# Attention phase: output-weight split shared 3:1 between vector and gpsimd engines, weight and value loads interleaved with page loads

A Trainium2 kernel in raw Bass, reviewed for correctness before it was run.

## The reference

~~~python
import numpy as np
import jax
import jax.numpy as jnp
def _softmax(x, axis=-1):
    return jax.nn.softmax(x, axis=axis)
def _gelu(x):
    return jax.nn.gelu(x, approximate=True)
def _silu(x):
    return jax.nn.silu(x)
def _sigmoid(x):
    return jax.nn.sigmoid(x)
def _layernorm(x, axis=-1, eps=1e-05):
    m = jnp.mean(x, axis=axis, keepdims=True)
    v = jnp.var(x, axis=axis, keepdims=True)
    return (x - m) / jnp.sqrt(v + eps)
def _scatter_add(tgt, idx, src, axis=0):
    return tgt.at[idx].add(src)
def _segment_sum(src, seg, n):
    return jax.ops.segment_sum(src, seg, n)
kernel_name = 'mk_cond_resid_d2_seqx_r8_8d8e6d'
def setup_inputs(seed: int=0):
    np.random.seed(seed)
    _w = jnp.asarray
    def _rec_inputs():
        import jax
        import jax.numpy as jnp
        _rk = jax.random.key(seed)
        x = -7.109e-05 + 0.9999 * jax.random.normal(jax.random.fold_in(_rk, 1), (32, 32, 512), jnp.float32)
        _lenS = 32 - jax.random.randint(jax.random.fold_in(_rk, 7), (32,), 0, max(1, 32 // 4) + 1, jnp.int32)
        _lenS2 = 32 - jax.random.randint(jax.random.fold_in(_rk, 8), (32,), 0, max(1, 32 // 4) + 1, jnp.int32)
        itok_B_0_30 = jax.random.randint(jax.random.fold_in(_rk, 11), (32,), 0, 31, jnp.int32)
        itok_Bx16_0_63 = jax.random.randint(jax.random.fold_in(_rk, 12), (32, 16), 0, 64, jnp.int32)
        itok_B_207_1644 = jax.random.randint(jax.random.fold_in(_rk, 13), (32,), 207, 1645, jnp.int32)
        return (x, itok_B_0_30, itok_Bx16_0_63, itok_B_207_1644)
    x, itok_B_0_30, itok_Bx16_0_63, itok_B_207_1644 = _rec_inputs()
    def _L0_cond_setup():
        import jax, jax.numpy as jnp
        import numpy as np
        B, C, D, T, S = (64, 32, 32, 512, 32)
        key = jax.random.key(seed)
        k1, k2, k3 = jax.random.split(key, 3)
        x = jax.random.normal(k1, (B, C, T), dtype=jnp.float32)
        subjects = jax.random.randint(k2, (B,), 0, S, dtype=jnp.int64)
        weights = jax.random.normal(k3, (S, C, D), dtype=jnp.float32) * (1.0 / np.sqrt(C))
        return {'x': x, 'subjects': subjects, 'weights': weights}
    _L0_cond_all = _L0_cond_setup()
    _L0_cond_in = {k: v for k, v in _L0_cond_all.items() if k in ('weights',)}
    del _L0_cond_all
    def _L1_cond_setup():
        import jax, jax.numpy as jnp
        import numpy as np
        B, S, HID = (4, 128, 512)
        D, HQ, HK = (128, 32, 8)
        PAGES, PSIZE, NPP = (64, 32, 16)
        THETA = 10000.0
        EPS = 1e-06
        SCALE = 1.0 / float(np.sqrt(D))
        def _rmsnorm(t, w):
            var = jnp.mean(t * t, axis=-1, keepdims=True)
            return t * jax.lax.rsqrt(var + EPS) * w
        def _rope(t, pos):
            inv_freq = 1.0 / THETA ** (jnp.arange(0, D, 2, dtype=jnp.float32) / D)
            freqs = pos[..., None].astype(jnp.float32) * inv_freq
            cos = jnp.cos(freqs)[:, :, None, :]
            sin = jnp.sin(freqs)[:, :, None, :]
            t1, t2 = (t[..., :D // 2], t[..., D // 2:])
            return jnp.concatenate([t1 * cos - t2 * sin, t2 * cos + t1 * sin], axis=-1)
        key = jax.random.key(seed)
        ks = jax.random.split(key, 10)
        x = jax.random.normal(ks[0], (B, S, HID), jnp.float32)
        Wq = jax.random.normal(ks[1], (HQ * D, HID), jnp.float32) * 0.02
        Wk = jax.random.normal(ks[2], (HK * D, HID), jnp.float32) * 0.02
        Wv = jax.random.normal(ks[3], (HK * D, HID), jnp.float32) * 0.02
        Wo = jax.random.normal(ks[4], (HID, HQ * D), jnp.float32) * 0.02
        q_norm_w = jax.random.uniform(ks[5], (D,), jnp.float32)
        k_norm_w = jax.random.uniform(ks[6], (D,), jnp.float32)
        k_cache = jax.random.normal(ks[7], (PAGES, PSIZE, HK, D), jnp.float32)
        v_cache = jax.random.normal(ks[8], (PAGES, PSIZE, HK, D), jnp.float32)
        block_table = jnp.arange(B * NPP, dtype=jnp.int32).reshape(B, NPP)
        cache_seqlens = jax.random.randint(ks[9], (B,), 0, 475).astype(jnp.int32)
        return dict(x=x, Wq=Wq, Wk=Wk, Wv=Wv, Wo=Wo, q_norm_w=q_norm_w, k_norm_w=k_norm_w, k_cache=k_cache, v_cache=v_cache, block_table=block_table, cache_seqlens=cache_seqlens)
    _L1_cond_all = _L1_cond_setup()
    _L1_cond_in = {k: v for k, v in _L1_cond_all.items() if k in ('Wq', 'Wk', 'Wv', 'Wo', 'q_norm_w', 'k_norm_w', 'k_cache', 'v_cache')}
    del _L1_cond_all
    return {'x': x, 'itok_B_0_30': itok_B_0_30, 'itok_Bx16_0_63': itok_Bx16_0_63, 'itok_B_207_1644': itok_B_207_1644, 'L0_cond_weights': _L0_cond_in['weights'], 'L1_cond_Wq': _L1_cond_in['Wq'], 'L1_cond_Wk': _L1_cond_in['Wk'], 'L1_cond_Wv': _L1_cond_in['Wv'], 'L1_cond_Wo': _L1_cond_in['Wo'], 'L1_cond_q_norm_w': _L1_cond_in['q_norm_w'], 'L1_cond_k_norm_w': _L1_cond_in['k_norm_w'], 'L1_cond_k_cache': _L1_cond_in['k_cache'], 'L1_cond_v_cache': _L1_cond_in['v_cache']}
def reference(x, itok_B_0_30, itok_Bx16_0_63, itok_B_207_1644, L0_cond_weights, L1_cond_Wq, L1_cond_Wk, L1_cond_Wv, L1_cond_Wo, L1_cond_q_norm_w, L1_cond_k_norm_w, L1_cond_k_cache, L1_cond_v_cache):
    import jax
    import jax.numpy as jnp
    def _L0_cond_ref(x, subjects, weights):
        import jax, jax.numpy as jnp
        import numpy as np
        B, C, D, T, S = (64, 32, 32, 512, 32)
        w = weights[subjects]
        return jnp.einsum('bct,bcd->bdt', x, w)
    def _L1_cond_ref(x, Wq, Wk, Wv, Wo, q_norm_w, k_norm_w, k_cache, v_cache, block_table, cache_seqlens):
        import jax, jax.numpy as jnp
        import numpy as np
        B, S, HID = (4, 128, 512)
        D, HQ, HK = (128, 32, 8)
        PAGES, PSIZE, NPP = (64, 32, 16)
        THETA = 10000.0
        EPS = 1e-06
        SCALE = 1.0 / float(np.sqrt(D))
        def _rmsnorm(t, w):
            var = jnp.mean(t * t, axis=-1, keepdims=True)
            return t * jax.lax.rsqrt(var + EPS) * w
        def _rope(t, pos):
            inv_freq = 1.0 / THETA ** (jnp.arange(0, D, 2, dtype=jnp.float32) / D)
            freqs = pos[..., None].astype(jnp.float32) * inv_freq
            cos = jnp.cos(freqs)[:, :, None, :]
            sin = jnp.sin(freqs)[:, :, None, :]
            t1, t2 = (t[..., :D // 2], t[..., D // 2:])
            return jnp.concatenate([t1 * cos - t2 * sin, t2 * cos + t1 * sin], axis=-1)
        bsz, seqlen, _ = x.shape
        q = jnp.einsum('bsd,ed->bse', x, Wq).reshape(bsz, seqlen, HQ, D)
        k = jnp.einsum('bsd,ed->bse', x, Wk).reshape(bsz, seqlen, HK, D)
        v = jnp.einsum('bsd,ed->bse', x, Wv).reshape(bsz, seqlen, HK, D)
        q = _rmsnorm(q, q_norm_w)
        k = _rmsnorm(k, k_norm_w)
        pos = cache_seqlens[:, None] + jnp.arange(seqlen)[None, :]
        q = _rope(q, pos)
        k = _rope(k, pos)
        L = NPP * PSIZE
        kc = k_cache[block_table].reshape(bsz, L, HK, D)
        vc = v_cache[block_table].reshape(bsz, L, HK, D)
        k_all = jnp.concatenate([kc, k], axis=1)
        v_all = jnp.concatenate([vc, v], axis=1)
        valid_c = jnp.arange(L)[None, :] < cache_seqlens[:, None]
        valid = jnp.concatenate([valid_c, jnp.ones((bsz, seqlen), dtype=bool)], axis=1)
        rep = HQ // HK
        k_all = jnp.repeat(k_all, rep, axis=2)
        v_all = jnp.repeat(v_all, rep, axis=2)
        scores = jnp.einsum('bqhd,bkhd->bhqk', q, k_all) * SCALE
        scores = jnp.where(valid[:, None, None, :], scores, -1e+30)
        probs = jax.nn.softmax(scores, axis=-1)
        o = jnp.einsum('bhqk,bkhd->bqhd', probs, v_all)
        o = o.reshape(bsz, seqlen, HQ * D)
        return jnp.einsum('bse,de->bsd', o, Wo)
    x = x + _L0_cond_ref(x, itok_B_0_30, L0_cond_weights)
    x = x + _L1_cond_ref(x, L1_cond_Wq, L1_cond_Wk, L1_cond_Wv, L1_cond_Wo, L1_cond_q_norm_w, L1_cond_k_norm_w, L1_cond_k_cache, L1_cond_v_cache, itok_Bx16_0_63, itok_B_207_1644)
    return x
_drawn_inputs = setup_inputs
def setup_inputs(seed=0):
    import zlib
    import numpy as np
    out = dict(_drawn_inputs(seed))
    spreads = {}
    factors = {'L1_cond_Wk': 51.442,
     'L1_cond_Wv': 63.273,
     'L1_cond_q_norm_w': 3.514,
     'L1_cond_k_norm_w': 49.187,
     'L1_cond_k_cache': 8.0,
     'L1_cond_v_cache': 8.0}
    for name, (base, spread) in spreads.items():
        noise = np.random.default_rng([zlib.crc32(name.encode()), seed]).standard_normal(out[name].shape)
        drawn = base * np.exp(spread * noise) if base else spread * noise
        out[name] = jnp.asarray(drawn.astype(out[name].dtype))
    for name, factor in factors.items():
        out[name] = (out[name] * factor).astype(out[name].dtype)
    return out
~~~

## The kernel before

This version passed the check below.

Parts that the change does not touch are left out, as marked.

~~~python
from contextlib import ExitStack
import numpy as np
import concourse.bass as bass
from concourse import mybir
F32 = mybir.dt.float32
F32R = mybir.dt.float32r
F16 = mybir.dt.float16
I32 = mybir.dt.int32
ALU = mybir.AluOpType
ACT = mybir.ActivationFunctionType
SP_ENGINE = mybir.EngineType.SP
AX_X = mybir.AxisListType.X
P = 128
B, SEQ, HID = 32, 32, 512
D, HQ, HK = 128, 32, 8
PAGES, PSIZE, NPP = 64, 32, 16
L = NPP * PSIZE
KEYS = L + SEQ
EPS = 1e-6
SCALE = 1.0 / float(np.sqrt(D))
MASKED = 1e30
HALF_D = D // 2
MASK_W = SEQ + L + SEQ
GB = P // SEQ
NG = B // GB
KC = HID // P
CH = 512
HPC = CH // D
SCALE_BITS = 14
P_SCALE = 2.0**SCALE_BITS
FLOOR_QK, FLOOR_V = 1e-12, 1e-25
BIGGEST = 1e38
SPLIT = 2 * PSIZE
BLK = HPC * SPLIT
NHALF = HK // HPC
NCH = L // P
TWO_PI = 2.0 * np.pi
# ... lines 38 to 40 left out
ROUND_MAGIC = 1.5 * 2.0**23
PI_BELOW = 3.1415925
def words(tile):
    return tile[:].bitcast(F32)
def build(nc, x, seq_idx, table, seqlens, l0_w, wq, wk, wv, wo_t, qw, kw, k_cache, v_cache,
          ident_d, key_pos_d, inv_freq_d, tok_pos_d, block_mask_d, out):
    persist = ExitStack()
    NKCH = PAGES // GB
    ROWS2 = 2 * P
    NWV = HK * D // ROWS2
    NWO = HQ // 2
    NSCAN = 2 * NKCH + NWV + NWO
    NSUM = NSCAN + NG
    NTOP = 5
    QS, KS, VS, WS = 0, 1, 2, 3
    def allocate(stack):
        def sb(name, shape, dt=F32):
            return stack.enter_context(nc.sbuf_tensor(name, shape, dt))
        def psum(name, shape):
            return stack.enter_context(nc.psum_tensor(name, shape, F32))
        return sb, psum
    def sem(name):
        return persist.enter_context(nc.semaphore(name))
    k_pages_t = nc.dram_tensor("k_pages_t", (PAGES, D, NHALF * BLK), F16).ap()
    k_new_t = nc.dram_tensor("k_new_t", (B, D, NHALF * BLK), F16).ap()
    q_t = nc.dram_tensor("q_t", (B, D, HK * BLK), F16).ap()
    v_pages = nc.dram_tensor("v_pages", (PAGES * PSIZE, HK * 2 * D), F16).ap()
    v_new = nc.dram_tensor("v_new", (B, SEQ, HK, 2 * D), F16).ap()
    x0_d = nc.dram_tensor("x0_d", (NG, P, HID), F32).ap()
# ... lines 70 to 99 left out
    block_mask = sb("block_mask", [P, GB])
    page_of = sb("page_of", [P, B * NCH])
    subj_all = sb("subj_all", [P, B], I32)
    w_rows = sb("w_rows", [P, NG], I32)
# ... lines 104 to 114 left out
    NCN = 3
    c_nat = [sb(f"c_nat{i}", [P, HK * D]) for i in range(NCN)]
    c_stage = [sb(f"c_stage{i}", [P, 2 * HK * D], F16) for i in range(2)]
    x0 = sb("x0", [P, NG, HID])
    abs_sums = sb("abs_sums", [P, NSUM])
# ... lines 120 to 127 left out
    NPJ = 3
# ... lines 129 to 137 left out
    NST = 6
# ... lines 139 to 147 left out
    for i in range(2):
        kt.append(sb(f"kt{i}", [P, (NPP + 1) * NHALF * BLK], F16))
        qt.append(sb(f"qt{i}", [P, HK, BLK], F16))
    vs = [sb(f"vs{i}", [P, NCH, HK, 2, D], F16) for i in range(2)]
    mask = [sb(f"mask{i}", [P, MASK_W]) for i in range(2)]
    NPR = 6
# ... lines 154 to 157 left out
    NPT = 4
    pt_hi = [sb(f"pt_hi{i}", [P, NCH, P], F16) for i in range(NPT)]
    pt_lo = [sb(f"pt_lo{i}", [P, NCH, P], F16) for i in range(NPT)]
    ptn = [sb(f"ptn{i}", [4 * SEQ, 2, P], F16) for i in range(2)]
    wo_hi = sb("wo_hi", [P, HQ, HID], F16)
    wo_lo = sb("wo_lo", [P, HQ, HID], F16)
    ot_hi = sb("ot_hi", [P, HQ, GB, SEQ], F16)
    ot_lo = sb("ot_lo", [P, HQ, GB, SEQ], F16)
    result = [sb(f"result{i}", [P, HID]) for i in range(2)]
    NWS = 3
    wo_nat = [sb(f"wo_nat{i}", [P, HID]) for i in range(NWS)]
    y_part_sum = wo_nat[0]
    ps_s = psum("ps_s", [P, 3 * CH])
    NTB = 3
# ... lines 172 to 192 left out
    d_const2 = sem("d_const2")
    d_kt = [sem(f"d_kt{i}") for i in range(2)]
    d_qt = [sem(f"d_qt{i}") for i in range(2)]
    d_vs = [sem(f"d_vs{i}") for i in range(2)]
    d_vn = [sem(f"d_vn{i}") for i in range(2)]
    d_wo = [sem(f"d_wo{i}") for i in range(NWS)]
    d_res = [sem(f"d_res{i}") for i in range(2)]
    d_out = [sem(f"d_out{i}") for i in range(2)]
# ... lines 201 to 206 left out
    v_rec, p_norm = sem("v_rec"), sem("p_norm")
    a_wohi, v_wolo, p_wosc, p_wolo = sem("a_wohi"), sem("v_wolo"), sem("p_wosc"), sem("p_wolo")
    a_othi, v_otlo, t_y, v_y, v_res = sem("a_othi"), sem("v_otlo"), sem("t_y"), sem("v_y"), sem("v_res")
    chunks = [("q", wq, c) for c in range(HK)] + [("k", wk, 0), ("k", wk, 1), ("v", wv, 0), ("v", wv, 1)]
    units = [(c, g) for c in range(len(chunks)) for g in range(NG)]
    NU = len(units)
    NN = NG * (HK + NHALF)
# ... lines 214 to 222 left out
    PER_UNIT = {u: [] for u in range(NU)}
# ... lines 224 to 233 left out
    k_units = [u for u in range(K0, V0) for _ in range(1 + u % 2)]
    assert len(k_units) >= NKCH * NHALF
    for n in range(NKCH * NHALF):
        PER_UNIT[k_units[n]].append(("tr", "k", n // NHALF, n % NHALF))
    for n in range(NKCH):
        PER_UNIT[V0 + n * (V1 - V0) // NKCH].append(("vc", n))
    PREFETCH = NU - 10
    for u in range(NU):
# ... lines 242 to 251 left out
        c, g = units[u]
        if c + 1 < len(chunks) and g % 2 == 0:
            tasks.append(("tr", "w", c + 1, g // 2))
        tasks += [t for t in PER_UNIT[u] if t[0] == "tr"]
# ... lines 256 to 262 left out
    for t in tasks:
        if t[0] == "post" or t[:2] == ("tr", "k") or (t[:2] == ("tr", "w") and t[2] > 0):
            kept.append(t)
            in_banks = [n for n, k in enumerate(kept) if k[0] == "tr"]
            if len(in_banks) > 2:
                dve_tasks += kept[:in_banks[0] + 1]
                kept = kept[in_banks[0] + 1:]
        elif t[0] == "norm":
            dve_tasks += [t] + kept
            kept = []
        elif t[0] in ("normed", "add", "root") or (t[0] == "proj" and t[1] < NN):
            dve_tasks.append(t)
        else:
# ... lines 276 to 278 left out
    NHB = B * NHALF
    NP2 = B * HK
    AHEAD, BEHIND = 3, 2
    STEPS = NP2 + HPC + 4
    GSTEPS = GB * HK
    YPARTS = 4
    YHEADS = HQ // YPARTS
    NBG = GB * NHALF
    def at(i, place):
        n, rest = divmod(i - place, HPC)
        return n if rest == 0 and 0 <= n < NHB else None
    TN, TNE, OE = HPC - 1, HPC, HPC + 2
    tjobs = []
    for i in range(NP2):
        tjobs.append(("t", i))
        if at(i, TN) is not None:
            tjobs.append(("tn", at(i, TN)))
    tjob_no = {t: n for n, t in enumerate(tjobs)}
    def y_part(i):
        g, k = divmod(i - (GSTEPS + 2), GSTEPS)
        return (g, k) if 0 <= g < NG and k < YPARTS else None
    def y_out(i):
        g, rest = divmod(i - (GSTEPS + 2 + YPARTS), GSTEPS)
        return g if 0 <= g < NG and rest == 0 else None
    FIRST = (NPP // 2, NPP // 2 - 1)
    def score_cols(i):
        return (CH - SEQ * FIRST[0], CH + SEQ * (NPP + 1 - FIRST[0]))[i % 2]
    def mask_at(i):
        return SEQ * (1 - i % 2)
    def probs_of(i):
        return probs[:, (i % NPR) // 2, (i % 2) * KEYS:(i % 2 + 1) * KEYS]
    def col(tile, i):
        return tile[:, i % NPR:i % NPR + 1]
    def ot_of(tile, n):
        b, h = divmod(n, NHALF)
        hh = HQ // NHALF
        return tile[:, hh * h:hh * (h + 1), b % GB, :]
    def evacuated(eng, n):
        if n < 0:
            return
        kind, i = tjobs[n]
        if kind == "t":
            eng.wait_ge(v_tlo, i + 1)
        else:
            eng.wait_ge(v_tnlo, i + 1)
    def all_stored(eng):
        for i in range(NST):
            eng.wait_ge(d_st[i], 16 * (NU // NST))
        for i in range(2):
            eng.wait_ge(d_cst[i], 16 * NKCH)
    def k_staged(ch):
        return c_stage[ch % 2][:].rearrange("p (a h s f) -> p a h s f", a=GB, h=NHALF, s=2)
    def v_staged(ch):
        return c_stage[ch % 2][:].rearrange("p (j s d) -> p j s d", j=HK, s=2)
    with persist, nc.Block() as block:
        @block.sync
        def _(sp):
# ... lines 336 to 346 left out
            sp.dma_start(norm_k[:], kw.rearrange("(a d) -> a d", a=1).to_broadcast((P, D))).then_inc(d_const, 16)
            sp.dma_start(table_all[:], table.rearrange("(a b) n -> a (b n)", a=1).to_broadcast((P, B * NPP))
                         ).then_inc(d_const, 16)
            def load_w(c):
                kind, w, k = chunks[c]
                if c >= 2:
                    sp.wait_ge(t_tr, job_no[("w", c - 2, KC - 1)] + 1)
                src = w[k * CH:(k + 1) * CH, :].rearrange("(j p) h -> p j h", p=P)
                if kind == "k":
                    src = w.rearrange("(j e p) h -> e p j h", e=NHALF, p=P)[k]
                sp.dma_start(w_nat[c % 2][:], src).then_inc(d_w[c % 2], 16)
            def load_c(n):
                what, ch = passes[n]
                if what == "scan" and ch >= 2 * NKCH + NWV:
                    h0 = 2 * (ch - 2 * NKCH - NWV)
                    src = wo_t[:, h0:h0 + 2, :].rearrange("d j h -> d (j h)")
                elif what == "scan" and ch >= 2 * NKCH:
                    r0 = ROWS2 * (ch - 2 * NKCH)
                    src = wv[r0:r0 + ROWS2, :].rearrange("(p a) h -> p (a h)", a=2)
                else:
                    cache = v_cache if what == "v" or what == "scan" and ch >= NKCH else k_cache
                    ch %= NKCH
                    src = cache[GB * ch:GB * (ch + 1)].rearrange("a t h d -> (a t) (h d)")
                sp.dma_start(c_nat[n % NCN][:], src).then_inc(d_c[n % NCN], 16)
            def load_keys(b):
                s = b % 2
                if b >= 2:
                    sp.wait_ge(t_qk, HK * (b - 1))
                sp.dma_start(qt[s][:].rearrange("p j f -> p (j f)"), q_t[b]).then_inc(d_qt[s], 16)
                edge = kt[s][:].rearrange("p (a f) -> p a f", f=BLK)[:, 0:2 * NPP + 2:2 * NPP + 1, :]
                sp.dma_start(edge, k_new_t[b].rearrange("d (h f) -> d h f", h=NHALF)).then_inc(d_kt[s], 16)
                _, pages = nc.values_load_multi_w_load_instructions(
                    page_ids[0:1, b * NPP:(b + 1) * NPP], engines=[SP_ENGINE], min_val=0, max_val=PAGES - 1,
                    skip_runtime_bounds_check_because="page_ids is clamped to the pages on the vector engine")
                for pg, page in enumerate(pages):
                    to = BLK + pg * NHALF * BLK
                    sp.dma_start(kt[s][:, to:to + NHALF * BLK], k_pages_t[bass.ds(page, 1)].rearrange("a d f -> (a d) f")
                                 ).then_inc(d_kt[s], 16)
            def load_new_v(b):
                s = b % 2
                if b >= 2:
                    sp.wait_ge(t_pvn, NHALF * (b - 1))
                for j in range(4):
                    sp.dma_start(vn[s][SEQ * j:SEQ * (j + 1), :, j % 2],
                                 v_new[b].rearrange("t (m j) f -> j t m f", j=2)[j % 2]).then_inc(d_vn[s], 16)
            load_w(0)
            load_x(1)
            sp.wait_ge(d_gath, 16 * NG)
            load_w(1)
            sp.dma_start(key_pos[:], key_pos_d.to_broadcast((P, MASK_W))).then_inc(d_const2, 16)
            for n in range(NCN):
                load_c(n)
            for t in tasks:
                if t == ("proj", PREFETCH):
                    for i in range(NST):
                        sp.wait_ge(d_st[i], 16 * len(range(i, NN, NST)))
                    for i in range(2):
                        sp.wait_ge(d_cst[i], 16 * NKCH // 2)
                    sp.wait_ge(v_rope, 4)
                    sp.wait_ge(v_vrow, 1)
                    load_keys(0)
                if t[:2] == ("tr", "k") and t[3] == NHALF - 1:
                    ch = t[2]
                    sp.wait_ge(v_trlo, job_no[t[1:]] + 1)
# ... lines 411 to 426 left out
                if t[0] == "proj":
                    c, g = units[t[1]]
                    if g == 0 and c + 2 < len(chunks):
                        load_w(c + 2)
                if t[0] == "proj" and t[1] >= NN:
                    u = t[1]
                    c, g = units[u]
                    sp.wait_ge(v_proj, u + 1)
                    k = HPC * chunks[c][2]
                    sp.dma_start(v_new[GB * g:GB * (g + 1), :, k:k + HPC].rearrange("b t j f -> (b t) (j f)"),
                                 stage[u % NST][:]).then_inc(d_st[u % NST], 16)
                if t[0] == "post":
                    u = t[1]
                    c, g = units[u]
                    kind, _, k = chunks[c]
                    sp.wait_ge(v_rtlo, u + 1)
                    at_k = k if kind == "q" else NHALF - 1 - k
                    dst = (q_t if kind == "q" else k_new_t)[GB * g:GB * (g + 1), :, at_k * BLK:(at_k + 1) * BLK]
                    sp.dma_start(dst.rearrange("b d f -> d b f"), stage[u % NST][:].rearrange("p (b f) -> p b f", b=GB)
                                 ).then_inc(d_st[u % NST], 16)
            def load_wo(n):
                if n >= NWS:
                    sp.wait_ge(a_wohi, n - NWS + 1)
                    if (n - NWS) % 2 == 0:
                        sp.wait_ge(v_wolo, (n - NWS) // 2 + 1)
                    else:
                        sp.wait_ge(p_wolo, (n - NWS) // 2 + 1)
                sp.dma_start(wo_nat[n % NWS][:], wo_t[:, n, :]).then_inc(d_wo[n % NWS], 16)
            def load_residual(g):
                if g >= 2:
                    sp.wait_ge(d_out[g % 2], 16 * (g // 2))
                sp.dma_start(result[g % 2][:], x0_d[g]).then_inc(d_res[g % 2], 16)
            def store_out(g):
                sp.wait_ge(v_res, g + 1)
                sp.dma_start(out[GB * g:GB * (g + 1)].rearrange("b s t -> (b s) t"), result[g % 2][:]
                             ).then_inc(d_out[g % 2], 16)
            all_stored(sp)
            sp.wait_ge(p_zero, 2)
            sp.wait_ge(d_x0, 16)
            load_new_v(0)
            for n in range(NWS):
                load_wo(n)
            for b in range(B):
                if b + 1 < B:
                    load_keys(b + 1)
                    load_new_v(b + 1)
                if b < GB:
                    for n in range(NWS + HK * b, min(NWS + HK * (b + 1), HQ)):
                        load_wo(n)
                g, rest = divmod(b - 2, GB)
                if rest == 0:
                    if g >= 1:
                        store_out(g - 1)
                    load_residual(g)
            store_out(NG - 1)
            for i in range(2):
                sp.wait_ge(d_out[i], 16 * NG // 2)
        @block.gpsimd
        def _(pool):
            pool.wait_ge(v_rows, GB)
            for g in range(NG):
                pool.indirect_dma_start(w_gath[:, g, :], None, l0_w.rearrange("s c d -> (s c) d"),
                                        bass.IndirectOffsetOnAxis(ap=w_rows[:, g:g + 1], axis=0)
                                        ).then_inc(d_gath, 16)
            for i in range(2):
                pool.memset(vn[i][:], 0.0).then_inc(p_zero, 1)
            for t in tasks:
                if t[0] != "normed":
                    continue
                u = t[1]
                c, g = units[u]
                kind = chunks[c][0]
                pool.wait_ge(v_rope, 2 if kind == "q" else 4)
                pool.wait_ge(v_proj, u + 1)
                if u >= 2:
                    pool.wait_ge(v_roped, u - 1)
                s = u % 2
                a_tab = rope_a[kind][:, g:g + 1, :].to_broadcast((P, HPC, D))
                pool.tensor_tensor(rot_a[s][:], normed[s][:], a_tab, ALU.mult)
                for h in range(2):
                    b_tab = rope_b[kind][:, g:g + 1, h * HALF_D:(h + 1) * HALF_D].to_broadcast((P, HPC, HALF_D))
                    last = pool.tensor_tensor(rot_b[s][:, :, h * HALF_D:(h + 1) * HALF_D],
                                              normed[s][:, :, (1 - h) * HALF_D:(2 - h) * HALF_D], b_tab, ALU.mult)
                last.then_inc(p_rot, 1)
            def load_v(b):
                if b >= 2:
                    pool.wait_ge(t_pv, HK * (b - 1))
                for c in range(NCH):
                    pool.indirect_dma_start(vs[b % 2][:, c].rearrange("p j s d -> p (j s d)"), None, v_pages,
                                            bass.IndirectOffsetOnAxis(
                                                ap=v_row[:, b * NCH + c:b * NCH + c + 1], axis=0)
                                            ).then_inc(d_vs[b % 2], 16)
            for i in range(2):
                pool.wait_ge(d_cst[i], 16 * NKCH)
            pool.wait_ge(t_proj, NU)
            pool.wait_ge(v_rtlo, NN)
            load_v(0)
            def norm(i):
                pool.wait_ge(v_rec, i + 1)
                pool.tensor_scalar(probs_of(i), probs_of(i), col(recip, i), 1.0, ALU.mult, ALU.mult).then_inc(p_norm, 1)
            def wo_low(n):
                pool.wait_ge(a_wohi, n + 1)
                pool.tensor_scalar(wo_nat[n % NWS][:], wo_nat[n % NWS][:], scale[:, WS:WS + 1], 1.0, ALU.mult, ALU.mult
                                   ).then_inc(p_wosc, 1)
                pool.wait_ge(p_wosc, n // 2 + 1)
                pool.tensor_tensor(wo_lo[:, n, :], wo_nat[n % NWS][:], wo_hi[:, n, :], ALU.subtract).then_inc(p_wolo, 1)
            norm(0)
            norm(1)
            pool.wait_ge(d_kt[1], 16 * (NPP + 1))
            load_v(1)
            for i in range(NP2):
                if i + 2 < NP2:
                    norm(i + 2)
                if i < HQ and i % 2 == 1:
                    wo_low(i)
                b, rest = divmod(i - 2, HK)
                if rest == 0 and 2 <= b + 1 < B:
                    load_v(b + 1)
        @block.scalar
        def _(act):
            act.wait_ge(v_ang, 1)
            act.activation(sin_t[:], red_a[:], ACT.Sin)
            act.activation(cos_t[:], red_b[:], ACT.Sin).then_inc(a_sin, 1)
            act.wait_ge(d_const, 16 * 5)
            for i, w in enumerate((norm_q, norm_k)):
                act.activation(squares[i][:, 0, :], w[:], ACT.Abs, accum_out=norm_sums[:, i:i + 1]).then_inc(a_nsum, 1)
            for t in tasks:
                if t[0] == "tr":
                    n = job_no[t[1:]]
                    act.wait_ge(t_tr, n + 1)
                    src = ps_tr[n % 2][:]
                    if t[1] == "x":
                        act.activation(squares[t[2] % 2][:].rearrange("p h d -> p (h d)"), x0[:, t[2], :], ACT.Abs,
                                       accum_out=abs_sums[:, NSCAN + t[2]:NSCAN + t[2] + 1]).then_inc(a_xsum, 1)
                        act.activation(x0t_hi[:, :, t[2] * P:(t[2] + 1) * P],
                                       src.rearrange("p (k t) -> p k t", k=KC), ACT.Copy).then_inc(a_trhi, 1)
# ... lines 563 to 577 left out
                elif t[0] == "vc":
# ... lines 579 to 581 left out
                    act.wait_ge(d_cst[ch % 2], 16 * ((NKCH + ch) // 2))
                    act.activation(v_staged(ch)[:, :, 0, :], c_nat[n % NCN][:].rearrange("p (j d) -> p j d", j=HK),
                                   ACT.Copy, scale=scale[:, VS:VS + 1]).then_inc(a_vchi, 1)
                elif t[0] == "proj":
# ... lines 586 to 630 left out
            def ot_hi_of(n):
                act.wait_ge(t_pvn, n + 1)
                g, first = divmod(n, NBG)
                if first == 0 and g >= 1:
                    act.wait_ge(t_y, g)
                act.activation(ot_of(ot_hi, n), ps_o[n % 2][:].rearrange("p (h t) -> p h t", t=SEQ), ACT.Copy,
                               scale=1.0 / P_SCALE).then_inc(a_othi, 1)
            def wo_high(n):
                act.wait_ge(d_wo[n % NWS], 16 * (n // NWS + 1))
                act.activation(wo_hi[:, n, :], wo_nat[n % NWS][:], ACT.Copy, scale=scale[:, WS:WS + 1]
                               ).then_inc(a_wohi, 1)
            for i in range(AHEAD):
                exp(i)
            for i in range(STEPS):
                if at(i, OE) is not None:
                    ot_hi_of(at(i, OE))
                if at(i, TNE) is not None:
                    tn_hi(at(i, TNE))
                if i < NP2:
                    t_hi(i)
                if i + AHEAD < NP2:
                    exp(i + AHEAD)
                if i < HQ:
                    wo_high(i)
        @block.vector
        def _(dve):
# ... lines 657 to 683 left out
            link(dve.tensor_tensor(red_b[:], angle[:], turns[:], ALU.subtract))
            link(dve.tensor_scalar(red_b[:], red_b[:], PI_BELOW, -PI_BELOW, ALU.min, ALU.max))
            dve.tensor_scalar(red_a[:], red_a[:], PI_BELOW, -PI_BELOW, ALU.min, ALU.max).then_inc(v_ang, 1)
            dve.wait_ge(d_const, 16 * 5)
            link(dve.tensor_scalar(page_f[:], table_all[:], 0.0, float(PAGES - 1), ALU.max, ALU.min))
            dve.tensor_copy(page_ids[:], page_f[0:1, :])
            for a in range(GB):
# ... lines 691 to 696 left out
            def set_scale(cols, floor):
                link(dve.tensor_scalar(bound[:, cols], bound[:, cols], floor, BIGGEST, ALU.max, ALU.min))
                link(dve.tensor_scalar(power[:, cols].bitcast(I32), bound[:, cols].bitcast(I32), 0x7F800000, None,
                                       ALU.bitwise_and))
                link(dve.tensor_scalar(scale[:, cols].bitcast(I32), power[:, cols].bitcast(I32), -1.0,
                                       float((254 + SCALE_BITS) << 23), ALU.mult, ALU.add))
                return dve.tensor_scalar(unscale[:, cols], power[:, cols], 2.0**-SCALE_BITS, None, ALU.mult)
            def half(t, h):
                return t[:, h * HALF_D:(h + 1) * HALF_D].rearrange("p (a f) -> p a f", a=1
                                                                  ).to_broadcast((P, NG, HALF_D))
            def rope_tables(kind, w, h):
# ... lines 708 to 738 left out
            for t in dve_tasks:
# ... lines 740 to 767 left out
                elif t[0] == "vc":
                    ch = t[1]
                    dve.wait_ge(a_vchi, ch + 1)
                    src = c_nat[pass_no["v", ch] % NCN][:].rearrange("p (j d) -> p j d", j=HK)
                    dve.scalar_tensor_tensor(v_staged(ch)[:, :, 1, :], src, scale[:, VS:VS + 1], v_staged(ch)[:, :, 0, :],
                                             ALU.mult, ALU.subtract).then_inc(v_vclo, 1)
                elif t[0] == "tops":
# ... lines 775 to 777 left out
                    for n, width in enumerate((NKCH, NKCH, NWV, NWO, NG)):
                        dve.tensor_reduce(tops[:, n:n + 1], abs_sums[:, first:first + width], AX_X, ALU.max
                                          ).then_inc(v_tops, 1)
                        first += width
                elif t[0] == "top_row":
                    dve.wait_ge(t_top, 1)
                    link(dve.tensor_reduce(top_row[:], ps_top[0:NTOP, 0:P], AX_X, ALU.max))
                    dve.tensor_scalar(top_diag[:], ident[0:NTOP, 0:NTOP], top_row[:, 0:1], None, ALU.mult
                                      ).then_inc(v_diag2, 1)
                elif t[0] == "k_table":
                    rope_tables("k", norm_k, t[1])
                elif t[0] == "scales":
                    dve.wait_ge(t_bcast, 1)
                    link(dve.tensor_copy(top_all[:], ps_top[:, P:P + NTOP]))
                    link(dve.tensor_scalar(bound[:, KS:KS + 1], norm_sums[:, 1:2], float(np.sqrt(D)), top_all[:, 0:1],
                                           ALU.mult, ALU.max))
                    link(set_scale(slice(KS, KS + 1), FLOOR_QK))
                    link(dve.tensor_scalar(bound[:, VS:VS + 1], top_all[:, 4:5], top_all[:, 2:3], top_all[:, 1:2],
                                           ALU.mult, ALU.max))
                    link(dve.tensor_copy(bound[:, WS:WS + 1], top_all[:, 3:4]))
                    set_scale(slice(VS, WS + 1), FLOOR_V).then_inc(v_scale, 2)
# ... lines 799 to 802 left out
                    link(dve.tensor_scalar(mask_val[:], scale[:, KS:KS + 1], scale[:, QS:QS + 1], BIGGEST / MASKED,
                                           ALU.mult, ALU.min))
                    link(dve.tensor_scalar(mask_val[:], mask_val[:], MASKED, None, ALU.mult))
                    link(dve.tensor_scalar(norm_k[:], norm_k[:], float(np.sqrt(D)), scale[:, KS:KS + 1],
# ... lines 807 to 848 left out
            def masked_max(i):
# ... lines 850 to 854 left out
                dve.tensor_tensor_reduce(out=probs_of(i), in0=ps_s[:, score_cols(i):score_cols(i) + KEYS],
                                         in1=mask[(i // HK) % 2][:, mask_at(i):mask_at(i) + KEYS],
                                         scale=s_unscale[:, 0:1], scalar=3.0e38,
                                         op0=ALU.add, op1=ALU.min,
                                         accum_out=col(neg_max, i)).then_inc(v_max, 1)
            def reciprocal(i):
# ... lines 861 to 879 left out
            def wo_low(n):
                dve.wait_ge(a_wohi, n + 1)
                dve.scalar_tensor_tensor(wo_lo[:, n, :], wo_nat[n % NWS][:], scale[:, WS:WS + 1], wo_hi[:, n, :],
                                         ALU.mult, ALU.subtract).then_inc(v_wolo, 1)
            def add_residual(g):
                dve.wait_ge(t_y, g + 1)
# ... lines 886 to 894 left out
                masked_max(i)
                if i < 2:
                    reciprocal(i)
            for i in range(STEPS):
                if y_out(i) is not None:
                    add_residual(y_out(i))
                if at(i, OE) is not None:
                    ot_lo_of(at(i, OE))
                if at(i, TNE) is not None:
                    tn_lo(at(i, TNE))
                if i + 2 < NP2:
                    reciprocal(i + 2)
                if i + AHEAD < NP2:
                    if (i + AHEAD) % HK == 0:
                        make_mask((i + AHEAD) // HK)
                    masked_max(i + AHEAD)
                if i < NP2:
                    t_lo(i)
                if i < HQ and i % 2 == 0:
                    wo_low(i)
        @block.tensor
        def _(pe):
            def products(ps, pairs, first=True, last=True):
                for n, (a, b) in enumerate(pairs):
                    ins = pe.matmul(ps, a, b, start=first and n == 0, stop=last and n == len(pairs) - 1)
                return ins
            pe.wait_ge(d_const, 16 * 5)
            for t in tasks:
                if t[0] == "l0":
                    g = t[1]
                    pe.wait_ge(d_x, 32)
                    pe.wait_ge(v_diag, 1)
                    if g >= NPJ:
                        pe.wait_ge(v_x0, g - NPJ + 1)
                    pe.matmul(ps_proj[g % NPJ][:], w_diag[:, g].rearrange("p a d -> p (a d)"), x0[:, g, :],
                              start=True, stop=True).then_inc(t_l0, 1)
                elif t[0] == "tr":
# ... lines 932 to 981 left out
            def scores(i):
                b, jj = divmod(i, HK)
                s = b % 2
                if jj == 0:
                    pe.wait_ge(d_kt[s], 16 * (NPP + 1) * (b // 2 + 1))
                    pe.wait_ge(d_qt[s], 16 * (b // 2 + 1))
                if i >= 2:
# ... lines 989 to 992 left out
                c0, c1, c2 = score_cols(i), CH * (1 + e), score_cols(i) + KEYS
                parts = ((ps_s[:, c0:c1], 0, FIRST[e]), (ps_s[:, c1:c2], FIRST[e], NPP + 1))
                own, shared = parts[e], parts[1 - e]
                for n2, (a, b) in enumerate(((0, 0), (0, 1), (1, 0))):
# ... lines 997 to 1002 left out
            def transpose_p(i):
                pe.wait_ge(p_norm, i + 1)
                evacuated(pe, tjob_no["t", i] - NTB)
                for c in range(NCH):
                    ins = pe.transpose(ps_t[tjob_no["t", i] % NTB][:, c * P:(c + 1) * P],
                                       probs_of(i)[:, SEQ * (i % 2) + c * P:SEQ * (i % 2) + (c + 1) * P], ident[:])
# ... lines 1009 to 1015 left out
            def weigh(i):
                b, j = divmod(i, HK)
                n, jl = divmod(i, HPC)
                if j == 0:
                    pe.wait_ge(d_vs[b % 2], 16 * NCH * (b // 2 + 1))
                if jl == 0 and n >= 2:
                    pe.wait_ge(v_otlo, n - 1)
                    if n % NBG == 1:
                        pe.wait_ge(v_y, n // NBG)
                pe.wait_ge(v_tlo, i + 1)
                for c in range(NCH):
                    v = vs[b % 2][:, c, j]
                    for k, (p, part) in enumerate(((pt_hi, 0), (pt_lo, 0), (pt_hi, 1))):
                        ins = pe.matmul(ps_o[n % 2][:, jl * P:(jl + 1) * P], v[:, part, :], p[i % NPT][:, c, :],
                                        start=jl == 0 and c == 0 and k == 0, stop=False, skip_group_check=True)
                ins.then_inc(t_pv, 1)
            def weigh_new(n):
                b, h = divmod(n, NHALF)
                if h == 0:
                    pe.wait_ge(d_vn[b % 2], 64 * (b // 2 + 1))
                pe.wait_ge(v_tnlo, n + 1)
                for m in range(2):
                    for e in range(2):
                        v = vn[b % 2][:, 2 * h + m, e]
                        jl = 2 * m + e
                        for rows, part in ((4 * SEQ, 0), (2 * SEQ, 1)):
                            ins = pe.matmul(ps_o[n % 2][:, jl * P:(jl + 1) * P], v[0:rows, part * D:(part + 1) * D],
                                            ptn[n % 2][0:rows, m, :], start=False, stop=m == 1 and e == 1 and part == 1,
                                            skip_group_check=True)
                ins.then_inc(t_pvn, 1)
            def project_out(g, k):
                if g == 0:
                    pe.wait_ge(v_wolo, (YHEADS * (k + 1)) // 2)
                    pe.wait_ge(p_wolo, (YHEADS * (k + 1)) // 2)
                if k == 0:
                    pe.wait_ge(v_otlo, NBG * (g + 1))
                for h in range(YHEADS * k, YHEADS * (k + 1)):
                    hi, lo = (o[:, h].rearrange("p b t -> p (b t)") for o in (ot_hi, ot_lo))
                    ins = products(ps_y[:], [(hi, wo_hi[:, h, :]), (hi, wo_lo[:, h, :]), (lo, wo_hi[:, h, :])],
                                   first=h == 0, last=h == HQ - 1)
                if k == YPARTS - 1:
                    ins.then_inc(t_y, 1)
            for i in range(AHEAD):
                scores(i)
            for i in range(STEPS):
                if i < NP2:
                    transpose_p(i)
                if at(i, TN) is not None:
                    transpose_new(at(i, TN))
                if i + AHEAD < NP2:
                    scores(i + AHEAD)
                if BEHIND <= i < NP2 + BEHIND:
                    weigh(i - BEHIND)
                if at(i, HPC - 1 + BEHIND) is not None:
                    weigh_new(at(i, HPC - 1 + BEHIND))
                if y_part(i) is not None:
                    project_out(*y_part(i))
_INS = ["x", "itok_B_0_30", "itok_Bx16_0_63", "itok_B_207_1644", "L0_cond_weights", "L1_cond_Wq", "L1_cond_Wk",
        "L1_cond_Wv", "L1_cond_Wo", "L1_cond_q_norm_w", "L1_cond_k_norm_w", "L1_cond_k_cache", "L1_cond_v_cache"]
def constants():
    theta = np.float32(10000.0)
    inv_freq = np.float32(1) / np.power(theta, np.arange(0, D, 2, dtype=np.float32) / np.float32(D))
    part = np.arange(P)
    return {
        "ident": np.eye(P, dtype=np.float32),
        "key_pos": np.pad(np.arange(L, dtype=np.float32), SEQ, constant_values=-1.0)[None, :],
# ... lines 1082 to 1085 left out
def kernel(**inputs):
# ... lines 1087 to 1091 left out
    for name, a in given:
        if name == "L1_cond_Wo":
            a = np.ascontiguousarray(a.reshape(HID, HQ, D).transpose(2, 1, 0))
        arrays[f"in_{name}"] = a
        args.append(nc.dram_tensor(f"in_{name}", a.shape, mybir.dt.from_np(a.dtype), kind="ExternalInput").ap())
    out = nc.dram_tensor("out_0", (B, SEQ, HID), F32, kind="ExternalOutput").ap()
    build(nc, *args, out)
    r = run_bass_kernel_spmd(nc, [arrays], core_ids=[0])
    return r.results[0]["out_0"]
~~~

## The change

The change rebalances work in the attention phase. The gpsimd engine now forms the low half of only every fourth output-projection head and the vector engine forms the rest. The sync engine slips output-weight loads between the key-page loads of the next batch. The gpsimd engine issues the four value gathers of a batch one at a time over several steps, and the early gather for batch 1 is gated on the first new-value load rather than on the keys of batch 1.

~~~diff
--- before.py
+++ after.py
@@ -308,8 +308,12 @@
     def probs_of(i):
         return probs[:, (i % NPR) // 2, (i % 2) * KEYS:(i % 2 + 1) * KEYS]
     def col(tile, i):
         return tile[:, i % NPR:i % NPR + 1]
+    def on_pool(n):
+        return n % 4 == 3
+    def by_pool(n):
+        return n // 4
     def ot_of(tile, n):
         b, h = divmod(n, NHALF)
         hh = HQ // NHALF
         return tile[:, hh * h:hh * (h + 1), b % GB, :]
@@ -367,9 +371,9 @@
                     cache = v_cache if what == "v" or what == "scan" and ch >= NKCH else k_cache
                     ch %= NKCH
                     src = cache[GB * ch:GB * (ch + 1)].rearrange("a t h d -> (a t) (h d)")
                 sp.dma_start(c_nat[n % NCN][:], src).then_inc(d_c[n % NCN], 16)
-            def load_keys(b):
+            def load_keys(b, between=()):
                 s = b % 2
                 if b >= 2:
                     sp.wait_ge(t_qk, HK * (b - 1))
                 sp.dma_start(qt[s][:].rearrange("p j f -> p (j f)"), q_t[b]).then_inc(d_qt[s], 16)
@@ -381,8 +385,10 @@
                 for pg, page in enumerate(pages):
                     to = BLK + pg * NHALF * BLK
                     sp.dma_start(kt[s][:, to:to + NHALF * BLK], k_pages_t[bass.ds(page, 1)].rearrange("a d f -> (a d) f")
                                  ).then_inc(d_kt[s], 16)
+                    if pg % 3 == 2 and pg // 3 < len(between):
+                        load_wo(between[pg // 3])
             def load_new_v(b):
                 s = b % 2
                 if b >= 2:
                     sp.wait_ge(t_pvn, NHALF * (b - 1))
@@ -444,14 +450,15 @@
                     dst = (q_t if kind == "q" else k_new_t)[GB * g:GB * (g + 1), :, at_k * BLK:(at_k + 1) * BLK]
                     sp.dma_start(dst.rearrange("b d f -> d b f"), stage[u % NST][:].rearrange("p (b f) -> p b f", b=GB)
                                  ).then_inc(d_st[u % NST], 16)
             def load_wo(n):
-                if n >= NWS:
-                    sp.wait_ge(a_wohi, n - NWS + 1)
-                    if (n - NWS) % 2 == 0:
-                        sp.wait_ge(v_wolo, (n - NWS) // 2 + 1)
+                before = n - NWS
+                if before >= 0:
+                    sp.wait_ge(a_wohi, before + 1)
+                    if on_pool(before):
+                        sp.wait_ge(p_wolo, by_pool(before + 1))
                     else:
-                        sp.wait_ge(p_wolo, (n - NWS) // 2 + 1)
+                        sp.wait_ge(v_wolo, before + 1 - by_pool(before + 1))
                 sp.dma_start(wo_nat[n % NWS][:], wo_t[:, n, :]).then_inc(d_wo[n % NWS], 16)
             def load_residual(g):
                 if g >= 2:
                     sp.wait_ge(d_out[g % 2], 16 * (g // 2))
@@ -467,12 +474,12 @@
             for n in range(NWS):
                 load_wo(n)
             for b in range(B):
                 if b + 1 < B:
-                    load_keys(b + 1)
+                    pieces = range(max(NWS, HK * b - 1), min(HK * (b + 1) - 1, HQ))
+                    load_keys(b + 1, pieces)
                     load_new_v(b + 1)
-                if b < GB:
-                    for n in range(NWS + HK * b, min(NWS + HK * (b + 1), HQ)):
+                    for n in pieces[NPP // 3:]:
                         load_wo(n)
                 g, rest = divmod(b - 2, GB)
                 if rest == 0:
                     if g >= 1:
@@ -507,42 +514,43 @@
                     b_tab = rope_b[kind][:, g:g + 1, h * HALF_D:(h + 1) * HALF_D].to_broadcast((P, HPC, HALF_D))
                     last = pool.tensor_tensor(rot_b[s][:, :, h * HALF_D:(h + 1) * HALF_D],
                                               normed[s][:, :, (1 - h) * HALF_D:(2 - h) * HALF_D], b_tab, ALU.mult)
                 last.then_inc(p_rot, 1)
-            def load_v(b):
+            V_SLOTS = (0, 2, 3, 5)
+            def load_v(b, *chunks):
                 if b >= 2:
                     pool.wait_ge(t_pv, HK * (b - 1))
-                for c in range(NCH):
+                for c in chunks:
                     pool.indirect_dma_start(vs[b % 2][:, c].rearrange("p j s d -> p (j s d)"), None, v_pages,
                                             bass.IndirectOffsetOnAxis(
                                                 ap=v_row[:, b * NCH + c:b * NCH + c + 1], axis=0)
                                             ).then_inc(d_vs[b % 2], 16)
             for i in range(2):
                 pool.wait_ge(d_cst[i], 16 * NKCH)
             pool.wait_ge(t_proj, NU)
             pool.wait_ge(v_rtlo, NN)
-            load_v(0)
+            load_v(0, *range(NCH))
             def norm(i):
                 pool.wait_ge(v_rec, i + 1)
                 pool.tensor_scalar(probs_of(i), probs_of(i), col(recip, i), 1.0, ALU.mult, ALU.mult).then_inc(p_norm, 1)
             def wo_low(n):
                 pool.wait_ge(a_wohi, n + 1)
                 pool.tensor_scalar(wo_nat[n % NWS][:], wo_nat[n % NWS][:], scale[:, WS:WS + 1], 1.0, ALU.mult, ALU.mult
                                    ).then_inc(p_wosc, 1)
-                pool.wait_ge(p_wosc, n // 2 + 1)
+                pool.wait_ge(p_wosc, by_pool(n + 1))
                 pool.tensor_tensor(wo_lo[:, n, :], wo_nat[n % NWS][:], wo_hi[:, n, :], ALU.subtract).then_inc(p_wolo, 1)
             norm(0)
             norm(1)
-            pool.wait_ge(d_kt[1], 16 * (NPP + 1))
-            load_v(1)
+            pool.wait_ge(d_vn[0], 64)
+            load_v(1, *range(NCH))
             for i in range(NP2):
                 if i + 2 < NP2:
                     norm(i + 2)
-                if i < HQ and i % 2 == 1:
+                if i < HQ and on_pool(i):
                     wo_low(i)
                 b, rest = divmod(i - 2, HK)
-                if rest == 0 and 2 <= b + 1 < B:
-                    load_v(b + 1)
+                if rest in V_SLOTS and 2 <= b + 1 < B:
+                    load_v(b + 1, V_SLOTS.index(rest))
         @block.scalar
         def _(act):
             act.wait_ge(v_ang, 1)
             act.activation(sin_t[:], red_a[:], ACT.Sin)
@@ -909,9 +917,9 @@
                         make_mask((i + AHEAD) // HK)
                     masked_max(i + AHEAD)
                 if i < NP2:
                     t_lo(i)
-                if i < HQ and i % 2 == 0:
+                if i < HQ and not on_pool(i):
                     wo_low(i)
         @block.tensor
         def _(pe):
             def products(ps, pairs, first=True, last=True):
@@ -1044,10 +1052,10 @@
                                             skip_group_check=True)
                 ins.then_inc(t_pvn, 1)
             def project_out(g, k):
                 if g == 0:
-                    pe.wait_ge(v_wolo, (YHEADS * (k + 1)) // 2)
-                    pe.wait_ge(p_wolo, (YHEADS * (k + 1)) // 2)
+                    pe.wait_ge(v_wolo, YHEADS * (k + 1) - by_pool(YHEADS * (k + 1)))
+                    pe.wait_ge(p_wolo, by_pool(YHEADS * (k + 1)))
                 if k == 0:
                     pe.wait_ge(v_otlo, NBG * (g + 1))
                 for h in range(YHEADS * k, YHEADS * (k + 1)):
                     hi, lo = (o[:, h].rearrange("p b t -> p (b t)") for o in (ot_hi, ot_lo))
~~~

## The check

The check is the build for the chip, then a run in the instruction-level simulator with its race detector on. The run must end, and the outputs must be finite and agree with the reference within bounds. The ways it can end:

A. it passes
B. a data race: two accesses to the same memory (SBUF, PSUM or DRAM) that nothing orders, a PSUM bank conflict among them
C. a semaphore race: a wait that different increments can meet, or an increment or clear that is not ordered with a wait and can change what the wait sees
D. deadlock or hang: instructions wait on each other for ever, whether the build finds the cycle, the simulator stops, or the run times out
E. NaN or inf turns up in an output or on the way
F. wrong values: finite, but they differ from the reference by more than the check allows
G. a read of memory that was never written or still holds another tile's data, or an access out of bounds
H. the build refuses the kernel: no space, an operand or instruction that the hardware rules do not allow, or a check of the builder such as low-precision accumulation
I. the chip stops the program with an error

## The review, before the run

**Split counts.** `on_pool(n)` picks n = 3, 7, …, 31, so there are 8 gpsimd heads and 24 vector heads. `by_pool(n) = n // 4` is the number of gpsimd heads among 0..n-1.
- `load_wo(6)` has before = 3 and waits `p_wolo` >= 1.
- `load_wo(7)` has before = 4 and waits `v_wolo` >= 5 - 1 = 4, which covers heads 0, 1, 2, 4.
- `p_wosc` at n = 3 waits for 1, and at n = 31 for 8.
- `project_out(0, k)` waits for 6(k+1) and 2(k+1), reaching 24 and 8 at k = 3. Head 8k+7 is a gpsimd head, so its `p_wolo` also implies `a_wohi` >= 8k+8.

**`wo_nat` reuse, 3 slots.** Readers are ACT `wo_high` and one of the two `wo_low` functions. `load_wo` waits for both before it overwrites the slot. The gpsimd in-place scaling waits `a_wohi` first. `y_part_sum = wo_nat[0]` is last loaded for head 30, which is still a vector head, and `add_residual` waits `t_y`, which follows every `wo_low`. Safe.

**Coverage of the loads.** `pieces` is 3..6, 7..14, 15..22, 23..30, then 31, then empty. Inside `load_keys`, pg = 2, 5, 8, 11, 14 take indices 0..4, and `pieces[NPP // 3:]` starts at 5. Nothing is skipped or repeated. `load_keys(0)` runs before `load_wo` is defined, but its `between` is empty.

**Deadlock, the place that deserves the least trust.** SP now blocks on weight splitting in the middle of a key load.
- In `load_keys(1)`, `load_wo(6)` needs gpsimd `wo_low(3)`, which comes after `load_v(1, ...)`. The old gate on `d_kt[1]` would have closed a cycle. The new gate, `pool.wait_ge(d_vn[0], 64)`, needs only `load_new_v(0)`, which SP issues before the batch loop.
- Step 3 needs no batch-1 keys. PE first needs them at step 5, for `scores(8)`.
- In general `load_keys(b+1)` waits up to `load_wo(8b+3)`, hence `wo_low(8b)` at step 8b. Keys b+1 are needed at PE step 8b+5.
- `wo_high(8b-1)` needs `load_wo(8b-1)`, behind `t_qk` >= 8b, which PE meets at step 8b-4. The preceding `load_new_v(b)` needs `weigh_new(2b-3)` at step 8b-7.
- The tail `load_wo(8b+4)` sits behind `t_pvn` >= 2b, met at PE step 8b+1, and is consumed at step 8b+4.
- Head 31 waits `t_qk` >= 32 (step 28) and `wo_low(28)`, and is used at step 31.

Every wait points to an earlier step.

**Ordering lost by changing the gate.** Between `load_new_v(0)` and the end of the old `load_keys(1)`, SP performed no semaphore wait. `all_stored`, `p_zero` and `d_x0` precede both. `d_vn[0]` = 64 therefore gives gpsimd the same ordering against earlier users of the memory behind `vs[1]`.

**Semaphore race on `d_vn[0]`.** Four DMAs of 16 make 64. The next increments come from `load_new_v(2)`. SP issues it after `load_wo(6)` has waited for `p_wolo` >= 1, and that increment follows the gpsimd wait. `t_pvn` >= 2 orders it as well.

**Value gathers.** `V_SLOTS` maps rests 0, 2, 3, 5 to chunks 0..3, each adding 16 to `d_vs`, so a batch still totals 64. Each call waits `t_pv` >= 8(b-1), so batch b-2 has finished reading the buffer. For batch 2, chunk 3 is issued at gpsimd step 15. PE reaches `weigh(16)` at step 18, after `transpose_p(18)`, which needs `norm(18)` at gpsimd step 16. The last gather is at step 247 of 256. The parameter `chunks` shadows the outer list only inside `load_v`.

**Numerics and operands.** Both engines compute `wo * scale - wo_hi` into F16, and `scale` is a power of two by its bit construction. Shapes are unchanged, and the vector form was already used for even heads. No PSUM access changes.

**Registers.** The page registers stay live across the inserted static DMAs and waits, and no further register value is loaded.

The remaining risk is an omitted line that still assumes 16 increments per engine.

Chances: A 93%, B 2%, C 1%, D 2%, E 0.3%, F 0.6%, G 0.4%, H 0.5%, I 0.2%.

Forecast: A

## The result

The version passed the check. It also gave the right result on a Trainium2 chip.

## An earlier try

An earlier version of this change deadlocked:

~~~text
DeadlockException: Deadlock detected!
simulate(): machine quiescent with 39 timeline(s) still parked — deadlock:
  core 0 I-10934: parked on SemWait { wait: SyncWait { sync_type: semaphore, id: 166, ant_name: Some("t_qk"), wait_mode: sem_ge_imm, wait_value: Some(6), wait_reg: None }, receive_overhead_ns: 7 }
  core 0 I-10936: parked on DeviceAcquire { device: Engine { engine: DVE, component: WAIT_STAGE }, role: OTHER, parts: DeviceParts { mask: 65535, mode: 0 } }
  core 0 I-10938: parked on DeviceAcquire { device: Engine { engine: DVE, component: WAIT_STAGE }, role: OTHER, parts: DeviceParts { mask: 65535, mode: 0 } }
  core 0 I-10940: parked on DeviceAcquire { device: Engine { engine: DVE, component: WAIT_STAGE }, role: OTHER, parts: DeviceParts { mask: 65535, mode: 0 } }
  core 0 I-10943: parked on DeviceAcquire { device: Engine { engine: DVE, component: WAIT_STAGE }, role: OTHER, parts: DeviceParts { mask: 65535, mode: 0 } }
  core 0 I-15914: parked on DeviceAcquire { device: Engine { engine: PE, component: WAIT_STAGE }, role: OTHER, parts: DeviceParts { mask: 65535, mode: 0 } }
[cut]
~~~

From that version to this one:

~~~diff
--- before.py
+++ after.py
@@ -380,20 +380,20 @@
                 edge = kt[s][:].rearrange("p (a f) -> p a f", f=BLK)[:, 0:2 * NPP + 2:2 * NPP + 1, :]
                 sp.dma_start(edge, k_new_t[b].rearrange("d (h f) -> d h f", h=NHALF)).then_inc(d_kt[s], 16)
                 _, pages = nc.values_load_multi_w_load_instructions(
                     page_ids[0:1, b * NPP:(b + 1) * NPP], engines=[SP_ENGINE], min_val=0, max_val=PAGES - 1,
                     skip_runtime_bounds_check_because="page_ids is clamped to the pages on the vector engine")
                 for pg, page in enumerate(pages):
                     to = BLK + pg * NHALF * BLK
                     sp.dma_start(kt[s][:, to:to + NHALF * BLK], k_pages_t[bass.ds(page, 1)].rearrange("a d f -> (a d) f")
                                  ).then_inc(d_kt[s], 16)
-                    if pg % 2 == 1 and pg // 2 < len(between):
-                        load_wo(between[pg // 2])
+                    if pg % 3 == 2 and pg // 3 < len(between):
+                        load_wo(between[pg // 3])
             def load_new_v(b):
                 s = b % 2
                 if b >= 2:
                     sp.wait_ge(t_pvn, NHALF * (b - 1))
                 for j in range(4):
                     sp.dma_start(vn[s][SEQ * j:SEQ * (j + 1), :, j % 2],
                                  v_new[b].rearrange("t (m j) f -> j t m f", j=2)[j % 2]).then_inc(d_vn[s], 16)
             load_w(0)
             load_x(1)
@@ -469,21 +469,23 @@
                              ).then_inc(d_out[g % 2], 16)
             all_stored(sp)
             sp.wait_ge(p_zero, 2)
             sp.wait_ge(d_x0, 16)
             load_new_v(0)
             for n in range(NWS):
                 load_wo(n)
             for b in range(B):
                 if b + 1 < B:
-                    pieces = range(NWS + HK * b, min(NWS + HK * (b + 1), HQ)) if b < GB else ()
+                    pieces = range(max(NWS, HK * b - 1), min(HK * (b + 1) - 1, HQ))
                     load_keys(b + 1, pieces)
                     load_new_v(b + 1)
+                    for n in pieces[NPP // 3:]:
+                        load_wo(n)
                 g, rest = divmod(b - 2, GB)
                 if rest == 0:
                     if g >= 1:
                         store_out(g - 1)
                     load_residual(g)
             store_out(NG - 1)
             for i in range(2):
                 sp.wait_ge(d_out[i], 16 * NG // 2)
         @block.gpsimd
@@ -532,19 +534,19 @@
                 pool.tensor_scalar(probs_of(i), probs_of(i), col(recip, i), 1.0, ALU.mult, ALU.mult).then_inc(p_norm, 1)
             def wo_low(n):
                 pool.wait_ge(a_wohi, n + 1)
                 pool.tensor_scalar(wo_nat[n % NWS][:], wo_nat[n % NWS][:], scale[:, WS:WS + 1], 1.0, ALU.mult, ALU.mult
                                    ).then_inc(p_wosc, 1)
                 pool.wait_ge(p_wosc, by_pool(n + 1))
                 pool.tensor_tensor(wo_lo[:, n, :], wo_nat[n % NWS][:], wo_hi[:, n, :], ALU.subtract).then_inc(p_wolo, 1)
             norm(0)
             norm(1)
-            pool.wait_ge(d_kt[1], 16 * (NPP + 1))
+            pool.wait_ge(d_vn[0], 64)
             load_v(1, *range(NCH))
             for i in range(NP2):
                 if i + 2 < NP2:
                     norm(i + 2)
                 if i < HQ and on_pool(i):
                     wo_low(i)
                 b, rest = divmod(i - 2, HK)
                 if rest in V_SLOTS and 2 <= b + 1 < B:
                     load_v(b + 1, V_SLOTS.index(rest))
~~~

## Which parts matter

Each of these was run through the same check:

- the change without its part at lines 385 to 453 (from `def load_new_v(b):`) of the kernel before: deadlocked ("DeadlockException: Deadlock detected! / simulate(): machine quiescent with 49 timeline(s) still parked — deadlock: /   core 0 I-10888: parked on SemWait { wait: SyncWait { sync_type: semaphore, id: 175, ant_name: Some("a_tnhi"), wait_mode: sem_ge_imm, wait_value: Some(1), wait_reg: None }, receive_overhead_ns: 7 }")
- the change without its part at lines 523 to 531 (from `load_v(0)`) of the kernel before: deadlocked ("DeadlockException: Deadlock detected! / simulate(): machine quiescent with 21 timeline(s) still parked — deadlock: /   core 0 I-10931: parked on SemWait { wait: SyncWait { sync_type: semaphore, id: 166, ant_name: Some("t_qk"), wait_mode: sem_ge_imm, wait_value: Some(7), wait_reg: None }, receive_overhead_ns: 11 }")
- the change without its part at lines 913 to 1049 (from `if i < HQ and i % 2 == 0:`) of the kernel before: deadlocked ("DeadlockException: Deadlock detected! / simulate(): machine quiescent with 15 timeline(s) still parked — deadlock: /   core 0 I-11000: parked on SemWait { wait: SyncWait { sync_type: semaphore, id: 181, ant_name: Some("a_wohi"), wait_mode: sem_ge_imm, wait_value: Some(9), wait_reg: None }, receive_overhead_ns: 7 }")

## Why

**Weight loads inside a key load.** SP now stops inside `load_keys` at `load_wo(between[pg // 3])`, so any wait there holds back the remaining pages. For b = 1 to 3 the last such load is head 8b+3, which needs the split of head 8b, done at step 8b. For b = 4 the one such load is head 31, which needs the split of head 28, done at step 28. The keys being loaded are first needed by `scores(8b+8)`, at PE step 8b+5. For b = 0 the last is `load_wo(6)`, which needs gpsimd's `wo_low(3)` at step 3, while PE needs the batch 1 keys at step 5.

**The earlier try decides how narrow this is.** It kept `pool.wait_ge(d_kt[1], 16 * (NPP + 1))` and loaded a head after every second page. In code order:
- gpsimd has the gate after `norm(1)` and before `norm(2)`, which is in loop trip 0.
- PE step 2 has `transpose_p(2)`, which waits `p_norm` >= 3, before `scores(5)`.
- ACT step 2 has `t_hi(2)` before `wo_high(2)`.
- SP has `load_wo(5)` after page 5 and before pages 6 to 15.

So the gate waits for pages behind `load_wo(5)`. That load waits for `a_wohi` >= 3, which sits behind `t_hi(2)`, `transpose_p(2)`, `norm(2)` and the gate itself. PE has then finished five scores. This matches the vector engine's printed wait of 6 on `t_qk`, if `scores` adds one per call; that line is left out.

Changing the gate alone would not have been enough (not run). The earlier `range(NWS + HK * b, ...)` put `load_wo(8)` after page 11. It needs `v_wolo` >= 5, hence `wo_low(5)`, which follows `masked_max(8)` in vector step 5. That needs batch 1 keys whose pages 12 to 15 come after the load. The new range keeps heads 7 and up out of `load_keys(1)`.

**Every head loaded once.** In-page positions 0 to 4 and `pieces[NPP // 3:]` meet exactly. The run without lines 385 to 453 drops the in-page loads, so head 3 is never loaded. ACT stops at `wo_high(3)`, before `tn_hi(0)` in step 4, and the vector engine's `tn_lo(0)` comes in step 4. The print shows the wait for `a_tnhi` >= 1.

**Split counts.** Loop conditions and waits must use one rule. In the run without lines 913 to 1049, the vector engine splits even heads only. `load_wo(8)` needs `v_wolo` >= 5, and the fifth even head is head 8, which is not yet loaded. The printed wait of 9 on `a_wohi` is `wo_low(8)`.

**Value gathers.** `load_v(0, *range(NCH))` gives the 64 that `weigh(0)` waits for. The run without lines 523 to 531 calls `load_v(0)` with no chunks. `weigh(0)` comes after `scores(5)` in PE step 2 and never starts. Six scores are done and the print waits for 7. That part also restores `n // 2 + 1` on `p_wosc`, which would stop gpsimd at head 3, where it waits for 2 and has 1. The run stops before that point. In the loop, chunk 3 is issued at trip 8b+7, before the `norm(8b+10)` that PE needs ahead of `weigh(8b+8)`.

**The new gate.** `pool.wait_ge(d_vn[0], 64)` needs four DMAs that SP issues before its batch loop, so no `load_wo` stands in front of it. The next increments follow `load_wo(6)`, which waits for a gpsimd increment made after the gate.

**Not settled.** Whether a gate is needed before `load_v(1)` at all rests on left-out lines. No run tests the gate or `V_SLOTS` alone, and none shows speed.

## On a chip

The version gave the right result on a Trainium2 chip, so for that run nothing is left open; behaviour under other timings rests on the waits in the code. The Trainium skill's page on DMA says that only the full count shows that data has landed and that DMAs in flight on one semaphore can meet an early wait. Here `d_vn` and `d_vs` are awaited at the full 64 per batch, and the next batch on the same semaphore is held back until the earlier one has been consumed.

## The review in hindsight

The forecast was right. The deciding step was the comparison of each wait's step with the step at which the loaded keys are needed: "`load_keys(b+1)` waits up to `load_wo(8b+3)`, hence `wo_low(8b)` at step 8b. Keys b+1 are needed at PE step 8b+5." It also saw that the old gate on `d_kt[1]` would have closed a cycle, and the deadlock of the earlier try fits that.

The cycle that it names, through `load_wo(6)` and `wo_low(3)`, is real, but it is not the first that SP meets. With the old gate SP stops one load sooner, at `load_wo(5)`: `a_wohi` >= 3 needs `wo_high(2)`, which follows `t_hi(2)` on ACT, and that needs `norm(2)`, which is behind the gate. The general ordering argument is unaffected.

The count checks on `v_wolo`, `p_wolo` and `p_wosc` and the coverage check of `pieces` are the right ones. The first and third runs with parts left out show what a gap in the coverage and a mismatch in the count of `v_wolo` do; no run reaches a mismatch in `p_wolo` or `p_wosc`. The statement about ordering of the memory behind `vs[1]` leans on lines left out above; the pass agrees with it but does not prove the path.

## What to carry to other kernels

When a waiting operation is moved into the middle of another load sequence, list what that wait needs and check that none of it depends on the pages still to be issued, including work that merely comes earlier in the same engine's program. A startup gate on a whole load can become a cycle once that load contains waits of its own. When work is shared differently between two engines, change the loop conditions and every counted wait by the same rule. When a helper is changed to take its pieces as arguments, check that its calls together still produce the full count its consumer waits for.
